# A change to a kernel

A Trainium2 kernel in raw Bass for eight cores. Each change is traced through the code before it is run; then its result is given, and at the end why.

## The inputs

From the reference program:

~~~python
kernel_name = 'mk_conv_seq_d2_conv_nchw64_r2_8c1685'
~~~

The reference program's inputs, by name, type and shape, before any split over the cores:

~~~text
x: float32 [32, 32, 32, 32]
L0_conv_pe_g: float32 [32]
L0_conv_pe_b: float32 [32]
L0_conv_norm1_g: float32 [2, 32]
L0_conv_norm1_b: float32 [2, 32]
L0_conv_qkv_w: float32 [2, 32, 96]
L0_conv_qkv_b: float32 [2, 96]
L0_conv_proj_w: float32 [2, 32, 32]
L0_conv_proj_b: float32 [2, 32]
L0_conv_rpb: float32 [2, 225, 8]
L0_conv_norm2_g: float32 [2, 32]
L0_conv_norm2_b: float32 [2, 32]
L0_conv_fc1_w: float32 [2, 32, 64]
L0_conv_fc1_b: float32 [2, 64]
L0_conv_fc2_w: float32 [2, 64, 32]
L0_conv_fc2_b: float32 [2, 32]
L1_conv_Wg: float32 [16, 32]
L1_conv_bg: float32 [16]
L1_conv_Wz: float32 [32, 16]
L1_conv_bz: float32 [32]
~~~

## The kernel

This version passes the check below. Parts that the changes do not touch are left out, as marked.

~~~python
from contextlib import ExitStack
import numpy as np
import concourse.bass as bass
from concourse import mybir
F32 = mybir.dt.float32
F32R = mybir.dt.float32r
ACT = mybir.ActivationFunctionType
ALU = mybir.AluOpType
AX_X = mybir.AxisListType.X
P = 128
CORES = 8
C, SIDE = 32, 32
QUAD = P // C
IMGS = QUAD
TOK = SIDE * SIDE
WS, SHIFT, NH = 8, 4, 8
# ... lines 17 to 24 left out
UNITS0 = (SIDE // WS) * (SIDE // (2 * WS))
# ... lines 26 to 81 left out
def beside(cols):
# ... lines 83 to 86 left out
    return np.concatenate(list(cols.values()), 1), spans
# ... lines 88 to 119 left out
def build(nc, x, consts, spans, weights, places, biases, out):
    ctx = ExitStack()
    with ctx:
# ... lines 123 to 126 left out
        ps = ctx.enter_context(nc.psum_tensor("ps", [P, 8, HALF], F32))
        xa = sb("xa", [P, TOK])
        xb = sb("xb", [P, TOK])
# ... lines 130 to 184 left out
        hn = sb("hn", [P, TOK])
# ... lines 186 to 201 left out
        p_set, p_mask, s_onehot, s_ind, s_gw, s_bq0 = [sem(n) for n in (
            "p_set", "p_mask", "s_onehot", "s_ind", "s_gw", "s_bq0")]
# ... lines 204 to 206 left out
        s_wset, s_gain, s_lvl, s_level, s_byr = [sem(n) for n in "s_wset s_gain s_lvl s_level s_byr".split()]
        (s_cen, s_al, s_sq, s_var, s_ln, s_rstd, s_norm, s_aff, s_f1, s_gelu, s_half, s_f2, s_mres) = [
            [sem(f"s_{n}{h}") for h in range(HALVES)]
            for n in "cen al sq var ln rstd norm aff f1 gelu half f2 mres".split()]
        (a_hs, a_qk, a_v, a_q32, a_k32, a_qm, a_kb, a_qx, a_vx, a_mx, a_red, a_mt, a_mxx, a_s, a_exp,
         a_pv, a_nd, a_den, a_ld, a_rden, a_ots, a_pr, a_res, a_kbd) = [sem("a_" + n) for n in (
             "hs qk v q32 k32 qm kb qx vx mx red mt mxx s exp pv nd den ld rden ots pr res kbd".split())]
        (n_hi, n_lo, n_mx, n_red, n_m8, n_mt, n_cr, n_g, n_gv, n_s, n_exp, n_pv, n_y, n_z, n_nd, n_rcp, n_tmp,
         n_res, n_zero) = [sem("n_" + n) for n in (
             "hi lo mx red m8 mt cr g gv s exp pv y z nd rcp tmp res zero".split())]
# ... lines 217 to 221 left out
        def after(eng, signal, count):
            if count > 0:
                eng.wait_ge(signal, count)
# ... lines 225 to 238 left out
        def centred(pe, n, h, src):
            for j in range(QUAD):
                at = quarter(n, h, j)
                for i in range(QUAD):
                    r = slice(C * i, C * i + C)
                    mm = nc.tensor.matmul(centres[C * j:C * j + C, i], centre[r, r], src[r, at:at + P], start=True, stop=True)
            mm.then_inc(s_cen[h], 1)
        def variances(pe, n, h):
            pe.wait_ge(s_sq[h], n + 1)
            for i in range(QUAD):
                for j in range(QUAD):
                    r = slice(C * j, C * j + C)
                    mm = nc.tensor.matmul(spreads[C * i:C * i + C, j], share[r], sq[r, h, i * P:(i + 1) * P],
                                          start=True, stop=True)
            mm.then_inc(s_var[h], 1)
# ... lines 254 to 260 left out
        def centred_pairs(pe, n, h, src):
            for c in range(2):
                for j in range(QUAD):
                    at = quarter(n, h, j)
                    for i in (2 * c, 2 * c + 1):
                        r = slice(C * i, C * i + C)
                        mm = nc.tensor.matmul(ps[C * j:C * j + C, 2 + i % 2, P * c:P * c + P], centre[r, r], src[r, at:at + P],
# ... lines 268 to 286 left out
        def logs_pairs(act, n, h):
            act.wait_ge(s_var[h], n + 1)
            nc.scalar.activation(lnv[:, h].rearrange("p (c b t) -> p c b t", c=2, b=2), two_banks(2 * P), ACT.Ln,
                                 bias=const("eps")).then_inc(s_ln[h], 1)
        def aligned(h):
            return ps[:, 2 + h, :]
        def centred_aligned(pe, h):
            nc.tensor.matmul(aligned(h), centre, half_cols(xa, h), start=True, stop=True).then_inc(s_al[h], 1)
        def keep_clock(bank, n):
            for _ in range(n):
                nc.tensor.matmul(ps[:, bank, 0:P], centre, centre, start=True, stop=True)
        def squares(act, n, h):
            act.wait_ge(s_cen[h], n + 1)
            nc.scalar.activation(sq[:, h].rearrange("p (i t) -> p i t", i=QUAD), centres, ACT.Square).then_inc(s_sq[h], 1)
        def logs(act, n, h):
            act.wait_ge(s_var[h], n + 1)
            nc.scalar.activation(lnv[:, h].rearrange("p (j t) -> p j t", j=QUAD), spreads, ACT.Ln,
                                 bias=const("eps")).then_inc(s_ln[h], 1)
        def reciprocals(act, n, h):
            act.wait_ge(s_ln[h], n + 1)
            after(act, s_norm[h], n)
            nc.scalar.activation(rs[:, h], lnv[:, h], ACT.Exp, scale=-0.5).then_inc(s_rstd[h], 1)
        def deviations(act, n, h):
            logs(act, n, h)
            reciprocals(act, n, h)
        def normalised(dve, n, h, src, dst):
            dve.wait_ge(s_rstd[h], n + 1)
            at = quarter(n, h, 0)
            count = min(HALF, TOK - at)
            for first, to, size in ((at, 0, count), (0, count, HALF - count)):
                if size:
                    o = slice(h * HALF + to, h * HALF + to + size)
                    op = nc.vector.tensor_tensor(dst[:, o], src[:, first:first + size], rs[:, h, to:to + size], ALU.mult)
            op.then_inc(s_norm[h], 1)
        def embedded(dve, h):
            dve.wait_ge(s_al[h], 1)
            dve.wait_ge(s_rstd[h], 1)
            nc.vector.scalar_tensor_tensor(half_cols(xa, h), aligned(h), v("pe_g"), rs[:, h], ALU.mult, ALU.mult)\
                .then_inc(s_norm[h], 1)
            dve.wait_ge(s_norm[h], 1)
            nc.vector.tensor_scalar(half_cols(xa, h), half_cols(xa, h), v("pe_b"), None, ALU.add).then_inc(s_aff[h], 1)
# ... lines 328 to 334 left out
        def expand(pe, blk, h):
            pe.wait_ge(s_norm[h], 2 * blk + 3)
            for i in range(QUAD):
                for f in range(2):
                    r, o = slice(C * i, C * i + C), C * ((i + f) % QUAD)
                    at = 3 * C + C * f
                    mm = nc.tensor.matmul(hidden(h, f)[o:o + C], level[r, blk, at:at + C], half_cols(hn, h)[r],
                                          start=True, stop=True)
            mm.then_inc(s_f1[h], 1)
# ... lines 344 to 347 left out
        def contract(pe, blk, h):
            pe.wait_ge(s_gelu[h], 2 * blk + 2)
            for first in range(2):
                for i in range(QUAD):
                    for part in range(2):
                        f = (first + part) % 2
                        g = C * ((i + f) % QUAD)
                        mm = nc.tensor.matmul(folded(blk, h)[C * i:C * i + C, part], v(f"r2{blk}")[g:g + C, C * f:C * f + C],
                                              ge[g:g + C, h, f, part * (HALF // 2):(part + 1) * (HALF // 2)],
                                              start=(first == 0), stop=(first == 1))
                if first == 0:
                    mm.then_inc(s_half[h], 1)
                    pe.wait_ge(s_half[h], blk + 1)
            mm.then_inc(s_f2[h], 1)
        def mlp_residual(dve, blk, h):
            dve.wait_ge(s_f2[h], blk + 1)
            if blk == 1:
                for part in range(2):
                    at = (h * HALF + part * (HALF // 2) + SHIFT * SIDE) % TOK
                    pieces = [(at, 0, min(HALF // 2, TOK - at))]
                    if at + HALF // 2 > TOK:
                        pieces.append((0, TOK - at, at + HALF // 2 - TOK))
                    for first, to, size in pieces:
                        own = xb[:, first:first + size]
                        op = nc.vector.scalar_tensor_tensor(own, folded(blk, h)[:, part, to:to + size], v("f2b1"), own, ALU.add, ALU.add)
                op.then_inc(s_mres[h], 1)
                return
            for part in range(2):
                o = slice(h * HALF + part * (HALF // 2), h * HALF + (part + 1) * (HALF // 2))
                bank, from_rows, to_rows = [t.rearrange("p (y x) -> p y x", x=SIDE) for t in (folded(blk, h)[:, part], xa[:, o], xb[:, o])]
                for x0, x1, tx in ((SHIFT, SIDE, 0), (0, SHIFT, SIDE - SHIFT)):
                    op = nc.vector.scalar_tensor_tensor(to_rows[:, :, tx:tx + x1 - x0], bank[:, :, x0:x1], v("f2b0"),
                                                        from_rows[:, :, x0:x1], ALU.add, ALU.add)
            op.then_inc(s_mres[h], 1)
# ... lines 382 to 394 left out
        def last_of_block(u):
            return u % UNITS0 == UNITS0 - 1
# ... lines 397 to 399 left out
            return ps[:, bank, at:at + P].rearrange("p (w n) -> p w n", w=2)
        def masked_kind(u):
            if u < UNITS0:
                return None
            it, k = divmod(u % UNITS0, 2)
            return (1, 2)[k] if it == SIDE // WS - 1 else (None, 0)[k]
        def bias_query_loads(u):
            return 16 * ((0, 0) if u < UNITS0 else (2, 4) if u < 2 * UNITS0 - 2 else (4, 8))[u % 2]
        def pairs(tile, b, a):
# ... lines 409 to 415 stand in the diff
            def values(u, b, keyed):
                pe.wait_ge(a_hs, u + 1)
                pe.wait_ge(a_k32, keyed)
# ... lines 419 to 426 stand in the diff
                pe.wait_ge(a_hs, u + 1)
                after(pe, a_k32, u)
                after(pe, a_qx, u)
                after(pe, a_vx, u if u <= u0 + 1 or u == late_tokens else u - 1)
                after(pe, a_res, u - 3 if u == end - 1 else u - 4)
                nc.tensor.matmul(ps[:, 0, 0:P], wq[:, blk].rearrange("p i c -> p (i c)"), hs[:, u % 3, :], start=True, stop=True)
                nc.tensor.matmul(ps[:, 0, 2 * P:3 * P], wk[:, blk].rearrange("p i c -> p (i c)"), hs[:, u % 3, :],
                                 start=True, stop=True).then_inc(a_qk, 1)
            def max_scores(u, b, at):
                t = TILES[at]
                if at == 0:
                    pe.wait_ge(a_qm, u + 1)
                    pe.wait_ge(a_kb, 2 * u + 1)
                    after(pe, s_biask[b], bias_query_loads(u))
                if at == 0 and u < 2:
                    pe.wait_ge(s_bk0[b], 32)
                if at == 2:
                    pe.wait_ge(a_kb, 2 * u + 2)
                    if u == u0:
                        pe.wait_ge(a_kbd, blk + 1)
                after(pe, a_red, 4 * u + at - 1)
                nc.tensor.matmul(ps[:, 2 + at % 2, :], qm[:, b, t].rearrange("p j n -> p (j n)"),
                                 kbx[:, b, t].rearrange("p h m -> p (h m)"), start=True, stop=True).then_inc(a_mx, 1)
            def exp_scores(u, b, within):
                pe.wait_ge(a_k32, u + 1)
                pe.wait_ge(a_qx, u + 1)
                after(pe, a_exp, 4 * u)
# ... lines 454 to 474 left out
            def sums(u, b):
                pe.wait_ge(a_exp, 4 * u + 4)
# ... lines 477 to 481 left out
                        for g in range(4):
                            h = 2 * g + e
                            mm = nc.tensor.matmul(po[32 * g:32 * g + 32, WTOK * i:WTOK * i + WTOK], vx[:, b, i, h, :],
                                                  ex[:, b, i, WTOK * h:WTOK * h + WTOK], start=(e == 0), stop=(e == 1))
                mm.then_inc(a_pv, 1)
            def denominators(u, b):
                pe.wait_ge(a_nd, u + 1)
                nc.tensor.matmul(pdn, const("shift"), nd[:, b].rearrange("p i n -> p (i n)"),
                                 start=True, stop=True).then_inc(a_den, 1)
# ... lines 491 to 496 stand in the diff
                    for i in range(IMGS):
                        mm = nc.tensor.matmul(ppr(u)[C * i:C * i + C, w, :], wp[:, blk, w, :], ots[:, b, i, :],
                                              start=True, stop=True)
                mm.then_inc(a_pr, 1)
            def first_half_norm(part):
                if part == 0:
                    pe.wait_ge(a_res, u0 + n // 2)
                    pe.wait_ge(a_mxx, end - 1)
# ... lines 505 to 510 stand in the diff
                    centred_pairs(pe, 3, 1, xb)
                else:
# ... lines 513 to 518 stand in the diff
            ahead(1)
            max_scores(u0, 0, 2)
            max_scores(u0, 0, 3)
            queries_keys(u0 + 1, 1)
            ahead(2)
            for u in range(u0, end):
                b = u % 2
                late = u >= end - 3
# ... lines 527 to 532 stand in the diff
                    exp_scores(u, b, lambda part: None)
                if late:
                    pe.wait_ge(a_qx, min(u + 2, end))
                    project(u - 2, b, u + 1)
# ... lines 537 to 543 stand in the diff
                    pe.wait_ge(s_ln[0], mlp + 1)
                if waiting:
# ... lines 546 to 559 stand in the diff
                sums(u, b)
                if waiting:
                    queries_keys(u + 2, b)
                if u - 2 >= u0 and not late:
                    project(u - 2, b, min(u + 2, end))
# ... lines 565 to 582 stand in the diff
            def queries(u, b):
                act.wait_ge(a_qk, u + 1)
                after(act, a_qm, u - 1)
                after(act, a_qx, u - 1)
                nc.scalar.activation(q32[:, b], pq, ACT.Identity, bias=fold(blk, 0)).then_inc(a_q32, 1)
            def keys(u, b):
                after(act, a_s, 4 * u - 4)
                after(act, a_kb, 2 * u - 2)
                if u == u0 + 2:
                    act.wait_ge(a_kbd, blk + 1)
                nc.scalar.activation(k32[:, b], pk, ACT.Identity, bias=fold(blk, 1)).then_inc(a_k32, 1)
# ... lines 594 to 601 left out
            def exps(u, b, i):
                after(act, a_pv, u - 1)
                act.wait_ge(a_s, 4 * u + i + 1)
                nc.scalar.activation(ex[:, b, i, :], ps[:, EXP_BANKS[i], :], ACT.Exp).then_inc(a_exp, 1)
            def values(u, b):
                act.wait_ge(a_v, u + 1)
                after(act, a_pv, u - 1)
                if u == u0:
                    act.wait_ge(a_qx, u + 1)
                for w in range(2):
                    r = slice(64 * w, 64 * w + 64)
                    for e in range(2):
                        at = 8 * e + HD * w
                        op = nc.scalar.activation(
                            vx[r, b].rearrange("p i (g e) c -> p i g e c", e=2)[:, :, :, e, at:at + HD],
                            pvv[r, :, :, e], ACT.Copy)
                op.then_inc(a_vx, 1)
            def sums_copy(u, b):
# ... lines 620 to 629 stand in the diff
                    .then_inc(a_rden, 1)
            queries(u0, 0)
            keys(u0, 0)
            max_queries(u0, 0)
            ahead(0)
            values(u0, 0)
            ahead(1)
            queries(u0 + 1, 1)
            keys(u0 + 1, 1)
            max_queries(u0 + 1, 1)
# ... lines 640 to 642 left out
            for u in range(u0, end):
                b = u % 2
                waiting = blk == 1 and u == u0
                if u == end - 2:
                    squares_pairs(act, mlp, 0)
                if waiting:
                    squares_pairs(act, 3, 1)
                for i in range(IMGS):
                    if i == 2 and u == end - 2:
                        logs_pairs(act, mlp, 0)
                    if i == 2 and waiting:
                        logs_pairs(act, 3, 1)
                    exps(u, b, i)
                if u == end - 2:
# ... lines 657 to 672 stand in the diff
                    max_queries(u + 2, b)
                if u == end - 2:
                    for f in range(2):
# ... lines 676 to 686 stand in the diff
            end = u0 + n
            def first_keys(u):
                dve.wait_ge(a_k32, u + 1)
                after(dve, a_mx, 4 * u)
                r = slice(64, P)
                for w in range(2):
                    op = nc.vector.scalar_tensor_tensor(
                        pairs(kbx, 0, 1)[r, w], pk[r, w].unsqueeze(1).broadcast_to([64, NH, WTOK]), fold(blk, 1)[r],
                        head8[r].unsqueeze(2).broadcast_to([64, NH, WTOK]), ALU.add, ALU.mult)
                op.then_inc(a_kbd, 1)
            def spread(u, b):
                dve.wait_ge(a_k32, u + 1)
# ... lines 699 to 722 left out
            def residual(u):
                it, b = divmod(u - u0, 2)
                dve.wait_ge(a_pr, u + 1)
                for w in range(2):
                    window = ppr(u)[:, w, :].rearrange("p (r s) -> p r s", s=WS)
                    for r, count, y in strip(blk, it):
                        at = rows[:, y:y + count, 16 * b + 8 * w:16 * b + 8 * w + 8]
                        op = nc.vector.scalar_tensor_tensor(at, window[:, r:r + count], fold(blk, 3), at,
                                                            ALU.add, ALU.add)
                op.then_inc(a_res, 1)
            first_keys(u0)
            spread(u0, 0)
            ahead(0)
            for at in range(4):
                maxima(u0, 0, at)
            max_spread(u0, 0)
            ahead(1)
            for u in range(u0, end):
                b = u % 2
                if u0 <= u - 3 and u < end - 2:
# ... lines 743 to 748 stand in the diff
                    for at in range(4):
                        if u == end - 2 and at == 3:
                            normalised(dve, mlp, 0, tokens, hn)
                        maxima(u + 1, 1 - b, at)
                        if u == u0 and at == 0:
                            ahead(2)
# ... lines 755 to 771 stand in the diff
            def stage(u, it, keyed):
                pool.wait_ge(s_norm[half_of(blk, u)], norm + 1)
                pool.wait_ge(a_kb, keyed)
                after(pool, a_qk, u - 2)
                after(pool, a_v, u - 2)
                x = 16 * (u % 2)
                for w in range(2):
                    window = hs[:, u % 3, 64 * w:64 * w + 64].rearrange("p (r s) -> p r s", s=WS)
                    for r, count, y in strip(blk, it):
                        op = nc.gpsimd.tensor_copy(window[:, r:r + count],
                                                   rows[:, y:y + count, x + 8 * w:x + 8 * w + 8])
                op.then_inc(a_hs, 1)
            def spread(u, b, staged):
                pool.wait_ge(a_k32, u + 1)
                after(pool, a_mx, 4 * u - 4)
                pool.wait_ge(a_hs, staged)
                after(pool, a_ots, u - 3)
                for a in range(1 if u == u0 else 2):
                    r = slice(64 * a, 64 * a + 64)
                    nc.gpsimd.tensor_tensor(
                        pairs(kbx, b, a)[r], k32[r, b].unsqueeze(2).broadcast_to([64, 2, NH, WTOK]),
                        head8[r].unsqueeze(1).unsqueeze(3).broadcast_to([64, 2, NH, WTOK]), ALU.mult)\
                        .then_inc(a_kb, 2 if u == u0 else 1)
            def normalise(u, b, spreads):
                pool.wait_ge(a_kb, 2 * spreads)
                pool.wait_ge(a_rden, u + 1)
                pool.wait_ge(a_nd, u + 1)
                nc.gpsimd.tensor_tensor(ots[:, b], nd[:, b], rden[:, b], ALU.mult).then_inc(a_ots, 1)
# ... lines 800 to 808 left out
            def unit(i, k, inside):
# ... lines 810 to 818 left out
                else:
                    pool.wait_ge(a_kb, keyed)
                between(u - u0)
# ... lines 822 to 864 left out
        def weights_pool(pool, blk):
            own = img4.unsqueeze(2).broadcast_to([P, QUAD, C])
            pool.wait_ge(s_level, blk + 1)
            for n, w in enumerate((wq, wk, wv)):
                op = nc.gpsimd.tensor_tensor(w[:, blk], level[:, blk, C * n:C * n + C].unsqueeze(1).broadcast_to([P, QUAD, C]),
                                             own, ALU.mult)
            op.then_inc(s_wset, 1)
# ... lines 872 to 911 left out
        def bias_high(act, blk):
            act.wait_ge(s_byk[blk], 32)
            nc.scalar.activation(bst[:, blk], byk[:, blk], ACT.Copy).then_inc(s_byhi, 1)
        def bias_low(dve, blk):
            dve.wait_ge(s_byhi, blk + 1)
            nc.vector.tensor_tensor(bst[64:P, blk], byk[64:P, blk], bst[64:P, blk].bitcast(F32), ALU.subtract).then_inc(s_bst, 1)
# ... lines 918 to 933 left out
        def value_weights(pool):
            pool_settle(pool, nc.gpsimd.tensor_tensor(wg1[:], v("wg"), const("gone"), ALU.add))
            pool_settle(pool, nc.gpsimd.tensor_copy(wghi[:], wg1[:]))
            pool_settle(pool, nc.gpsimd.tensor_tensor(wglo[:], wg1[:], wghi[:].bitcast(F32), ALU.subtract))
            gp = const("gpart")
            nc.gpsimd.tensor_scalar(wgt[:], wghi[:].bitcast(F32), gp[:, 0:1], 0.0, ALU.mult, ALU.add)
            pool_settle(pool, nc.gpsimd.tensor_scalar(wgu[:], wglo[:].bitcast(F32), gp[:, 1:2], 0.0, ALU.mult, ALU.add))
            nc.gpsimd.tensor_tensor(gw[:], wgt[:], wgu[:], ALU.add).then_inc(s_gw, 1)
        def split(dve, h):
            dve.wait_ge(s_mres[h], 2)
            for first, count, to in turned(h):
                at = h * HALF + to
                op = nc.vector.tensor_copy(hi4[:, at:at + count], xb[:, first:first + count])
            op.then_inc(n_hi, 1)
            dve.wait_ge(n_hi, h + 1)
            for first, count, to in turned(h):
                at = h * HALF + to
                op = nc.vector.tensor_tensor(lo4[:, at:at + count], xb[:, first:first + count],
                                             hi4[:, at:at + count].bitcast(F32), ALU.subtract)
            op.then_inc(n_lo, 1)
        BLOCKS = TOK // P
        PARTS = HALVES * IMGS
        LEAD = 16
        SCORES = BLOCKS * PARTS
        QUEUED = BLOCKS // 2
        ROWS_AT, VALUES_AT = 10, 12
        SUMS_LAG, COPY_AT, FINISH_AT = 3, 11, 14
        STEPS = SCORES + LEAD + FINISH_AT + 4
        py = ps[:, 6, :]
# ... lines 963 to 965 left out
        AHEAD = QUEUED
# ... lines 967 to 969 left out
        def one_of(step, every, count):
            i, rest = divmod(step, every)
# ... lines 972 to 975 left out
        def first_operands(copy, h, which, signal):
            at = slice(h * HALF, (h + 1) * HALF)
            for dst, n, part in which:
                op = copy(dst[C * n:C * n + C, 0, at], part[0:C, at].bitcast(F32))
            op.then_inc(signal, 1)
        def nl_tensor(pe):
            def max_scores(m):
                i, s = divmod(m, 2 * BLOCKS)
                if s == 0:
                    pe.wait_ge(n_ops[i], OPERANDS)
                if m in (AHEAD, BLOCKS):
                    for signal in n_first:
                        pe.wait_ge(signal, 1 + m // BLOCKS)
                after(pe, n_red, m - 2)
                scores(ps[:, m % 3, :], lop[0:P - 1], rop[0:P - 1], i, *block_and_half(m)).then_inc(n_mx, 1)
            def max_scores_ahead(m):
                max_scores(m)
# ... lines 993 to 998 left out
            def values(i):
                pe.wait_ge(n_cr, 2 * i + 1)
                for m in range(BLOCKS):
                    mm = nc.tensor.matmul(pg[:, m, :], lop[:, i, m * P:(m + 1) * P], gw[:], start=True, stop=True)
                mm.then_inc(n_g, 1)
            def exp_scores(e):
                u, nb = divmod(e, BLOCKS)
                if nb == 0:
                    pe.wait_ge(n_c[u], 16)
                after(pe, n_exp, e - 2)
                scores(ps[:, 3 + e % 3, :], lop, rop, u // 2, nb, u % 2).then_inc(n_s, 1)
# ... lines 1010 to 1030 left out
            def rest():
                for step in range(STEPS):
                    e = step - LEAD
                    if AHEAD <= step < SCORES:
                        max_scores(step)
                    if AHEAD <= step < LEAD:
                        keep_clock(3, 1)
                    if 0 <= e < SCORES:
                        exp_scores(e)
                    if (q := one_of(e - SUMS_LAG - QUEUED + 1, QUEUED, 2 * PARTS)) is not None:
                        sums(q // 2, q % 2)
                    if (u := one_of(step - ROWS_AT, BLOCKS, PARTS)) is not None:
                        max_rows(u)
                    if (i := one_of(step - VALUES_AT, 2 * BLOCKS, IMGS)) is not None:
                        values(i)
                    if (u := one_of(e - FINISH_AT, BLOCKS, PARTS)) is not None:
                        finish(u)
            return max_scores_ahead, rest
# ... lines 1049 to 1055 left out
        def nl_vector(dve):
# ... lines 1057 to 1069 left out
            def invert_sums(u, part):
                at = part * P // 2
                if part == 0:
                    dve.wait_ge(n_nd, u + 1)
                    after(dve, n_tmp, u - 1)
                nc.vector.reciprocal(rcp[:, u % 2, at:at + P // 2], nd2[:, u % 2, P + at:P + at + P // 2])\
                    .then_inc(n_rcp, 1)
# ... lines 1077 to 1079 left out
                nc.vector.reciprocal(rcp[:, u % 2, :], pden).then_inc(n_rcp, 1)
                dve.wait_ge(n_rcp, 2 * u + 1)
                dve.wait_ge(n_res, u)
                nc.vector.tensor_tensor(tmp[:, u % 2, :], pnum, rcp[:, u % 2, :], ALU.mult).then_inc(n_tmp, 1)
                dve.wait_ge(n_tmp, u + 1)
                dve.wait_ge(n_xq[u], 16 * QUAD)
                dve.wait_ge(n_out[u % 2], 16 * QUAD * (u // 2))
                add_tokens(nc.vector, u).then_inc(n_res, 1)
            def rest():
                split(dve, 1)
# ... lines 1090 to 1096 stand in the diff
                        if (u := one_of(step - LEAD - FINISH_AT - 1 - 2 * part, BLOCKS, PARTS - 1)) is not None:
                            invert_sums(u, part)
                finish_last(PARTS - 1)
            return maxima, rest
        def nl_scalar(act):
            def shift_rows(u):
                act.wait_ge(n_mt, u + 1)
                nc.scalar.activation(cr[:, u % 2, :], pm, ACT.Copy).then_inc(n_cr, 1)
            def copy_values(i):
                act.wait_ge(n_g, i + 1)
# ... lines 1107 to 1117 left out
            for part in ((rop, 0, hi4), (rop, 1, hi4)), ((lop, 0, hi4),):
                first_operands(lambda out, at: nc.scalar.activation(out, at, ACT.Copy), 1, part, n_first[1])
            for step in range(STEPS):
                e = step - LEAD
# ... lines 1122 to 1125 left out
                if (u := one_of(step - ROWS_AT, BLOCKS, PARTS)) is not None:
                    shift_rows(u)
                if (i := one_of(step - VALUES_AT, 2 * BLOCKS, IMGS)) is not None:
# ... lines 1129 to 1148 left out
        def nl_sync(sp):
            def operands(i, at=slice(0, TOK)):
                r = slice(C * i, C * i + C)
                for dst, parts in ((lop, (hi4, lo4, hi4)), (rop, (hi4, hi4, lo4))):
                    for n, part in enumerate(parts):
                        sp.dma_start(dst[C * n:C * n + C, i, at].bitcast(F32), part[r, at].bitcast(F32)).then_inc(n_ops[i], 16)
# ... lines 1155 to 1159 left out
            def beside(u):
                i = u // 2
                for q in range(QUAD):
                    y = image_rows(u, q)
                    sp.dma_start(xq[C * q:C * q + C, u, :], xb[C * i:C * i + C, y * SIDE:y * SIDE + P]).then_inc(n_xq[u], 16)
# ... lines 1165 to 1188 left out
        TOTAL = 2 * UNITS0
# ... lines 1190 to 1194 left out
        def _(sp):
# ... lines 1196 to 1210 left out
            sp.wait_ge(a_mx, 4 * UNITS0)
# ... lines 1212 to 1221 left out
            for n in range(2):
                sp.wait_ge(n_out[n], 16 * QUAD * PARTS // 2)
        @block.gpsimd
        def _(pool):
            pool_settle(pool, attention_zeros(pool))
            pool.wait_ge(s_const, CONST_LOADED)
            pool.wait_ge(s_wts, 16)
            for blk in range(2):
                gains(pool, blk)
            bias_by_query(pool)
# ... lines 1232 to 1237 stand in the diff
                pool.wait_ge(s_late, 16)
                pool.wait_ge(a_kb, 2 * UNITS0)
                pool.wait_ge(a_hs, UNITS0)
                pool.wait_ge(a_ots, u - 1)
                for n, kind in enumerate(((PLAIN, RIGHT), (BELOW, BOTH))[u - (UNITS0 - 2)]):
# ... lines 1243 to 1254 stand in the diff
                    pool.wait_ge(a_kb, 2 * min(UNITS0 + u + 3, 2 * UNITS0))
                    pool.wait_ge(a_hs, min(UNITS0 + u + 4, 2 * UNITS0))
                    pool.wait_ge(a_ots, UNITS0 + max(u - 1, 0))
                    nc.gpsimd.memset(tile[0][3 * C:P, i].bitcast(F32), tile[1]).then_inc(n_zero, 1)
                    pool.wait_ge(n_zero, u + 1)
            att_pool(pool, UNITS0, UNITS0, xa, 3, rows_beside)
            nl_pool(pool)
        @block.tensor
        def _(pe):
            pe.wait_ge(s_const, CONST_LOADED)
            keep_clock(1, 2)
            pe.wait_ge(s_x[0], 16)
            centred(pe, 0, 0, xa)
            keep_clock(1, 1)
            variances(pe, 0, 0)
            centred_aligned(pe, 0)
            pe.wait_ge(s_x[1], 16)
            pe.wait_ge(s_ln[0], 1)
            centred(pe, 0, 1, xa)
# ... lines 1274 to 1276 left out
            centred(pe, 1, 0, xa)
            pe.wait_ge(s_rest, 16)
            fold_tensor(0)
            variances(pe, 1, 0)
            fold_tensor(1)
            pe.wait_ge(s_ln[0], 2)
            variances(pe, 0, 1)
# ... lines 1284 to 1286 left out
            pe.wait_ge(s_wset, 1)
            def first_scores(step):
                if step == 0:
                    pe.wait_ge(s_aff[1], 1)
                    pe.wait_ge(s_ln[1], 1)
                    centred(pe, 1, 1, xa)
                    for blk in range(2):
                        fold_values(pe, blk)
                    keep_clock(2, 2)
                    pe.wait_ge(s_onehot, 1)
                elif step == 1:
                    variances(pe, 1, 1)
                else:
# ... lines 1300 to 1310 stand in the diff
                    keep_clock(1, 4)
                elif step == 1:
                    pe.wait_ge(s_ln[1], 3)
                    expand(pe, 0, 1)
                else:
                    keep_clock(1, 3)
# ... lines 1317 to 1338 stand in the diff
            x_q = x.rearrange("i c h w -> (i c) (h w)")
            for h in range(HALVES):
                act.dma_start(half_cols(xa, h), x_q[:, h * HALF:(h + 1) * HALF]).then_inc(s_x[h], 16)
            for r in range(2):
                act.dma_start(byq[64 * r:64 * r + 64, 0], biases[0, 0]).then_inc(s_bq0, 16)
            table(EXP_AND_LN)
            act.wait_ge(s_const, CONST_LOADED)
            squares(act, 0, 0)
            deviations(act, 0, 0)
            squares(act, 0, 1)
            level_copies(act)
            squares(act, 1, 0)
            deviations(act, 1, 0)
            deviations(act, 0, 1)
            act.wait_ge(s_rest, 16)
            bias_high(act, 0)
            nc.scalar.activation(ind[:], const("ind").rearrange("p (t n) -> p t n", t=4), ACT.Copy).then_inc(s_ind, 1)
            act.wait_ge(s_fold, 1)
            act.wait_ge(s_onehot, 1)
            def first_constants(step):
                if step == 0:
                    squares(act, 1, 1)
# ... lines 1361 to 1372 stand in the diff
                    for f in range(2):
                        gelu(act, 0, 1, f)
                    table(EXP_AND_LN)
            att_scalar(act, UNITS0, UNITS0, 4, second_half)
            squares(act, 4, 1)
            deviations(act, 4, 1)
            table(GELU)
            for f in range(2):
                gelu(act, 1, 1, f)
            table(EXP_AND_LN)
            for h in range(HALVES):
                act.wait_ge(s_mres[h], 2)
            nl_scalar(act)
        @block.vector
        def _(dve):
# ... lines 1388 to 1391 left out
            for blk in range(2):
                fold_vector(dve, blk)
            normalised(dve, 1, 0, xa, xb)
            embedded(dve, 1)
            bias_low(dve, 0)
            def first_folds(step):
                if step == 1:
                    for blk in range(2):
                        fold_last(dve, blk)
# ... lines 1401 to 1420 stand in the diff
    import concourse.bacc as bacc
    from concourse.bass_utils import run_bass_kernel_spmd
    nc = bacc.Bacc("TRN2", target_bir_lowering=False, num_devices=CORES)
    consts, spans = shape_constants()
    repeated = {}
    def give(name, a):
        a = np.ascontiguousarray(a)
        repeated[name] = a
        return nc.dram_tensor(name, a.shape, mybir.dt.from_np(a.dtype), kind="ExternalInput").ap()
# ... lines 1430 to 1441 left out
~~~

## The check

Each version is built for the chip and then run in the instruction-level simulator with its race detector on. The run must end, and the outputs must be finite and agree with the reference within bounds. A version can fail by a data race, a semaphore race, a deadlock, NaN or inf, wrong values, a read of memory that it has not written, or a refusal by the build. The simulator fills memory that was never written with NaN and refuses most reads of bytes that still belong to an earlier tile.

## Change 1, to the kernel above

~~~diff
--- before.py
+++ after.py
@@ -409,7 +409,7 @@
             return tile[:, b].rearrange("p (w a) x n -> p w a x n", a=2)[:, :, a]
         def half_of(blk, u):
             return (u % UNITS0 // 2) // 2 if blk == 0 else min(u % UNITS0 // 2, 1)
-        def att_tensor(pe, u0, n, mlp, ahead, src):
+        def att_tensor(pe, u0, n, mlp, between, ahead, src):
             blk = u0 // n
             end = u0 + n
             late_tokens = u0 + 2 if blk == 1 else None
@@ -419,8 +419,7 @@
                 after(pe, a_vx, u)
                 if u > u0:
                     pe.wait_ge(a_qx, u + 1)
-                if u == end - 1:
-                    pe.wait_ge(a_res, u - 2)
+                    after(pe, a_res, u - 2 if u >= end - 2 else u - 3)
                 nc.tensor.matmul(ps[:, 0, P:2 * P], hs[:, u % 3, :], wv[:, blk].rearrange("p i c -> p (i c)"),
                                  start=True, stop=True).then_inc(a_v, 1)
             def queries_keys(u, b):
@@ -491,6 +490,7 @@
             def project(u, b, valued):
                 pe.wait_ge(a_ots, u + 1)
                 pe.wait_ge(a_vx, valued)
+                pe.wait_ge(a_k32, min(valued + 1, end))
                 if not last_of_block(u):
                     after(pe, a_res, u)
                 for w in range(2):
@@ -505,6 +505,9 @@
                     centred_pairs(pe, mlp, 0, src)
                 else:
                     variances_pairs(pe, mlp, 0)
+            def first_half_contract(part):
+                if part == 1:
+                    contract(pe, blk, 0)
             def second_half_norm(part):
                 if part == 0:
                     pe.wait_ge(s_mres[1], 1)
@@ -513,6 +516,7 @@
                     variances_pairs(pe, 3, 1)
             values(u0, 0, u0)
             queries_keys(u0, 0)
+            between()
             ahead(0)
             max_scores(u0, 0, 0)
             max_scores(u0, 0, 1)
@@ -527,6 +531,8 @@
                 waiting = late_tokens is not None and u == u0
                 if u == end - 2:
                     exp_scores(u, b, first_half_norm)
+                elif u == end - 1:
+                    exp_scores(u, b, first_half_contract)
                 elif waiting:
                     exp_scores(u, b, second_half_norm)
                 else:
@@ -537,7 +543,9 @@
                 if u == end - 1:
                     denominators(u - 1, 1 - b)
                     if blk == 0:
-                        contract(pe, blk, 0)
+                        pe.wait_ge(a_exp, 4 * end)
+                        pe.wait_ge(s_mres[0], 1)
+                        centred(pe, 3, 0, xb)
                     sums(u, b)
                     break
                 if u == end - 2:
@@ -546,14 +554,14 @@
                     pe.wait_ge(s_ln[1], 4)
                 max_scores(u + 1, 1 - b, 0)
                 max_scores(u + 1, 1 - b, 1)
+                values(u + 1, 1 - b, u + 2)
                 if u + 2 < end and not waiting:
                     queries_keys(u + 2, b)
-                max_scores(u + 1, 1 - b, 2)
                 if u == 1:
                     pe.wait_ge(s_late, 16)
                 if u > u0:
                     denominators(u - 1, 1 - b)
-                values(u + 1, 1 - b, u + 2 if waiting else min(u + 3, end))
+                max_scores(u + 1, 1 - b, 2)
                 max_scores(u + 1, 1 - b, 3)
                 if blk == 0 and u == u0:
                     pe.wait_ge(s_fold, FOLDED)
@@ -565,18 +573,11 @@
                 if u == end - 2:
                     pe.wait_ge(a_red, 4 * end)
                     expand(pe, blk, 0)
-            project(end - 2, 0, end)
-            if blk == 0:
-                pe.wait_ge(s_mres[0], 1)
-                centred(pe, 3, 0, xb)
-            denominators(end - 1, 1)
             if blk == 0:
                 variances(pe, 3, 0)
-            else:
-                contract(pe, blk, 0)
-            project(end - 1, 1, end)
-            if blk == 0:
-                keep_clock(3, 2)
+            project(end - 2, 0, end)
+            denominators(end - 1, 1)
+            return lambda: project(end - 1, 1, end)
         def att_scalar(act, u0, n, mlp, ahead):
             blk = u0 // n
             end = u0 + n
@@ -620,10 +621,11 @@
                 act.wait_ge(a_pv, u + 1)
                 after(act, a_ots, u - 1)
                 nc.scalar.activation(nd[:, b].rearrange("p i n -> p (i n)"), po, ACT.Copy).then_inc(a_nd, 1)
-            def invert_sums(u, b):
+            def sums_logs(u, b):
                 act.wait_ge(a_den, u + 1)
                 after(act, a_rden, u)
                 nc.scalar.activation(lden[:], pdn, ACT.Ln).then_inc(a_ld, 1)
+            def invert_sums(u, b):
                 act.wait_ge(a_ld, u + 1)
                 after(act, a_ots, u - 1)
                 nc.scalar.activation(rden[:, b].rearrange("p i n -> p (i n)"), lden[:], ACT.Exp, scale=-1.0)\
@@ -657,16 +659,22 @@
                     reciprocals(act, mlp, 0)
                 if waiting:
                     reciprocals(act, 3, 1)
+                if u > u0:
+                    sums_logs(u - 1, 1 - b)
+                if u + 1 < end:
+                    if u + 2 < end and not waiting:
+                        act.wait_ge(a_qk, u + 3)
+                    values(u + 1, 1 - b)
                 if u + 2 < end and not waiting:
                     staged(u + 2, b)
                 if u > u0:
                     invert_sums(u - 1, 1 - b)
-                if u + 1 < end:
-                    values(u + 1, 1 - b)
                 if u + 2 < end and not waiting:
                     max_queries(u + 2, b)
                 if u == end - 2:
                     table(GELU)
+                if blk == 0 and u == end - 1:
+                    squares(act, 3, 0)
                 sums_copy(u, b)
                 if waiting:
                     staged(u + 2, b)
@@ -676,11 +684,11 @@
                         gelu(act, blk, 0, f)
                     table(EXP_AND_LN)
             if blk == 0:
-                bias_high(act, 1)
-                squares(act, 3, 0)
+                deviations(act, 3, 0)
+            sums_logs(end - 1, 1)
             invert_sums(end - 1, 1)
             if blk == 0:
-                deviations(act, 3, 0)
+                bias_high(act, 1)
         def att_vector(dve, u0, n, tokens, mlp, ahead):
             rows = tokens[:].rearrange("p (y x) -> p y x", x=SIDE)
             blk = u0 // n
@@ -743,6 +751,10 @@
                     residual(u - 3)
                 if u + 1 < end:
                     spread(u + 1, 1 - b)
+                if u == end - 1:
+                    mlp_residual(dve, blk, 0)
+                    if blk == 1:
+                        split(dve, 0)
                 if u >= end - 3:
                     residual(u - 2)
                 if u + 1 < end:
@@ -755,17 +767,14 @@
                     max_spread(u + 1, 1 - b)
                 if u == u0:
                     ahead(3)
+            residual(end - 2)
             if blk == 0:
-                mlp_residual(dve, blk, 0)
-            residual(end - 2)
+                normalised(dve, 3, 0, xb, xa)
             dve.wait_ge(a_rden, end)
             dve.wait_ge(a_nd, end)
             dve.wait_ge(a_ots, end - 1)
             nc.vector.tensor_tensor(ots[:, 1], nd[:, 1], rden[:, 1], ALU.mult).then_inc(a_ots, 1)
             residual(end - 1)
-            if blk == 1:
-                mlp_residual(dve, blk, 0)
-                split(dve, 0)
         def att_pool(pool, u0, n, normed, norm, between):
             rows = normed[:].rearrange("p (y x) -> p y x", x=SIDE)
             blk = u0 // n
@@ -1090,7 +1099,7 @@
                 dve.wait_ge(n_lo, 2)
                 for part in ((rop, 2, lo4),), ((lop, 1, lo4), (lop, 2, hi4)):
                     first_operands(nc.vector.tensor_copy, 1, part, n_first[0])
-                for step in range(AHEAD - 1, STEPS):
+                for step in range(AHEAD, STEPS):
                     if step < SCORES:
                         maxima(step)
                     for part in range(2):
@@ -1232,6 +1241,10 @@
             pool.wait_ge(s_rest, 16)
             weights_pool(pool, 0)
             def between(u):
+                if u == 3:
+                    pool.wait_ge(a_kb, 2 * (u + 3))
+                    weights_pool(pool, 1)
+                    pool.wait_ge(s_wset, 2)
                 if u < UNITS0 - 2:
                     return
                 pool.wait_ge(s_bm, 32)
@@ -1243,12 +1256,9 @@
                     bias_masked(kind).then_inc(p_mask, 1)
                     pool.wait_ge(p_mask, 2 * (u - (UNITS0 - 2)) + n + 1)
                 if u == UNITS0 - 1:
-                    weights_pool(pool, 1)
-                    pool.wait_ge(s_wset, 2)
+                    value_weights(pool)
+                    pool.wait_ge(s_gw, 1)
             att_pool(pool, 0, UNITS0, xb, 1, between)
-            pool.wait_ge(a_ots, UNITS0)
-            value_weights(pool)
-            pool.wait_ge(s_gw, 1)
             def rows_beside(u):
                 tile, i = ((lop, 1.0), (rop, 0.0))[u % 2], u // 2
                 if i < IMGS:
@@ -1300,11 +1310,14 @@
                     pe.wait_ge(s_ind, 1)
                     pe.wait_ge(s_bst, 1)
                     pe.wait_ge(s_ln[1], 2)
-            att_tensor(pe, 0, UNITS0, 2, first_scores, xa)
-            pe.wait_ge(a_res, UNITS0)
-            pe.wait_ge(s_ln[0], 4)
-            centred(pe, 2, 1, xa)
+            last_projection = att_tensor(pe, 0, UNITS0, 2, lambda: None, first_scores, xa)
             pe.wait_ge(s_wset, 2)
+            def first_end():
+                last_projection()
+                keep_clock(3, 2)
+                pe.wait_ge(a_res, UNITS0)
+                pe.wait_ge(s_ln[0], 4)
+                centred(pe, 2, 1, xa)
             def second_half(step):
                 if step == 0:
                     variances(pe, 2, 1)
@@ -1317,22 +1330,24 @@
                     pe.wait_ge(a_mxx, UNITS0 + 1)
                     contract(pe, 0, 1)
                     pe.wait_ge(s_bst, 2)
-            att_tensor(pe, UNITS0, UNITS0, 4, second_half, xb)
+            last_projection = att_tensor(pe, UNITS0, UNITS0, 4, first_end, second_half, xb)
+            last_projection()
             pe.wait_ge(a_res, 2 * UNITS0)
             centred(pe, 4, 1, xb)
-            keep_clock(0, 1)
-            variances(pe, 4, 1)
-            keep_clock(0, 3)
-            pe.wait_ge(s_ln[1], 5)
-            expand(pe, 1, 1)
             pe.wait_ge(n_zero, 2 * IMGS)
             pe.wait_ge(s_gw, 1)
             max_scores_ahead, rest = nl_tensor(pe)
-            for m in range(AHEAD - 1):
-                max_scores_ahead(m)
+            max_scores_ahead(0)
+            max_scores_ahead(1)
+            variances(pe, 4, 1)
+            max_scores_ahead(2)
+            max_scores_ahead(3)
+            keep_clock(3, 2)
+            pe.wait_ge(s_ln[1], 5)
+            expand(pe, 1, 1)
+            keep_clock(3, 3)
             contract(pe, 1, 1)
-            max_scores_ahead(AHEAD - 1)
-            keep_clock(3, 10)
+            keep_clock(3, 7)
             rest()
         @block.scalar
         def _(act):
@@ -1361,12 +1376,12 @@
                 else:
                     deviations(act, 1, 1)
             att_scalar(act, 0, UNITS0, 2, first_constants)
-            squares(act, 2, 1)
             act.wait_ge(s_late, 16)
             nc.scalar.activation(cls[:], const("cls"), ACT.Copy)
             nc.scalar.activation(off[:], const("off").rearrange("p (t n) -> p t n", t=3), ACT.Copy)
             def second_half(step):
                 if step == 0:
+                    squares(act, 2, 1)
                     deviations(act, 2, 1)
                 else:
                     table(GELU)
@@ -1401,20 +1416,20 @@
                 elif step == 3:
                     normalised(dve, 1, 1, xa, xb)
             att_vector(dve, 0, UNITS0, xa, 2, first_folds)
-            normalised(dve, 3, 0, xb, xa)
-            bias_low(dve, 1)
             def second_half(step):
                 if step == 0:
                     normalised(dve, 2, 1, xa, hn)
                 elif step == 1:
+                    bias_low(dve, 1)
                     mlp_residual(dve, 0, 1)
                 elif step == 2:
                     normalised(dve, 3, 1, xb, xa)
             att_vector(dve, UNITS0, UNITS0, xb, 4, second_half)
-            normalised(dve, 4, 1, xb, hn)
             maxima_ahead, rest = nl_vector(dve)
             for m in range(AHEAD - 1):
                 maxima_ahead(m)
+            normalised(dve, 4, 1, xb, hn)
+            maxima_ahead(AHEAD - 1)
             mlp_residual(dve, 1, 1)
             rest()
 def kernel(**inputs):
~~~

### Trace

1. Hunks in order.
- `att_tensor` gains `between`. `values` waits on a_res for every u > u0.
- `project` gains a wait on a_k32.
- `first_half_contract` puts `contract(pe, blk, 0)` inside the last unit's `exp_scores`. `between()` runs after `queries_keys(u0, 0)`.
- `centred(pe, 3, 0, xb)` moves before the last `sums`. `values(u + 1)` moves ahead of `queries_keys(u + 2)`, and `max_scores(…, 2)` moves later. `variances(pe, 3, 0)` comes before `project(end - 2)`. The last projection is returned as a lambda.
- ACT: `sums_logs` is split from `invert_sums`, `values` moves earlier behind a wait a_qk >= u+3, `squares(3,0)` moves into the loop, and `bias_high(1)` moves last.
- DVE: `mlp_residual(blk,0)` and `split(0)` move into unit end-1, and `normalised(3,0)` moves before the last ots product.
- Non-local part: maxima AHEAD-1 leaves `rest` and is called directly.
- Pool: `weights_pool(1)` moves to between(3), `value_weights` to between(7).
- Main streams: `first_end`, `squares(2,1)` and `bias_low(1)` move, and the four ahead scores interleave with `variances(4,1)` and `expand(1,1)`.

2. Can PE overwrite bank 0 while ACT reads values? At a middle unit u=3, PE issues values(4) (a_v=5), then queries_keys(5) (a_qk=6), both in bank 0. ACT waits `act.wait_ge(a_qk, u + 3)` = 6 before values(4), so PE's bank 0 writes have ended. The next bank 0 write is project(1), which waits a_vx >= 5 and, newly, a_k32 >= 6. That covers values(4) and keys(5). At the waiting unit u=8, ACT does not wait for a_qk, but queries_keys(10) has u == late_tokens and waits a_vx >= 10, which is values(9) complete. At u=end-2 no queries_keys follows.

3. Can PE write bank 0 while DVE reads a projection? values(4) waits a_res >= 1. The projection from iteration 2 is project(0), so one residual suffices. At u=end-3=5, project(3) comes first, and values(6) waits a_res >= 4, residual 3 included. At u=6, project(4) precedes values(7), which waits a_res >= 5. The counts follow the last projection each time.

4. Do these waits form a cycle? DVE at u=3 starts with residual(0), which needs a_pr from PE iteration 2. At u=5 it runs residual(2), spread(6), residual(3) before maxima, and project(3) is before PE's values(6). For u=6, residual(4) follows project(4). All producers precede.
values(u+1) needs a_qx >= u+2 ahead of max_scores(u+1, 2). Would a_qx need all four maxima? The old queries_keys(u+2) already waited `after(pe, a_qx, u)` with that same number before max_scores(…, 2), and that code ran to its end, so the count does not depend on it.

5. ACT order within u=3: sums_logs(2) waits a_den >= 3. PE reaches denominators(2) after values(4) and queries_keys(5). Their ACT needs are a_vx >= 4 and a_k32 >= 5, both finished in ACT iteration 2. The a_qk wait is met by the same PE run. `lden` is single, and `after(act, a_rden, u)` guards its rewrite. No cycle.

6. Last unit, block 0, u=7. ACT finished gelu(0,0) in iteration 6, before exps(7), so contract in `exp_scores` can proceed. Gelu needs expand(0,0), which waits a_red >= 32, and DVE reads those maxima in iteration 6. DVE then runs mlp_residual(0,0) on s_f2[0] >= 1, then residual(5), which project(5) feeds. PE waits a_exp >= 32 and s_mres[0] >= 1, then centred(3,0). ACT squares(3,0) takes s_cen[0] >= 4, and sums(7) follows for sums_copy. No engine waits on a later item of its own queue.

7. Does variances(3,0) collide with sums_copy(7), since it no longer follows an a_nd wait? It waits only on s_sq. The bank definitions of `centres`, `spreads` and `po` are left out. Printed uses narrow them: keep_clock(1,1) ran while ACT read centres, centred_aligned(0) writes bank 2 while spreads may be read, the old keep_clock(0,3) and keep_clock(3,2) ran during logs. So spreads avoids 0, 2 and 3, and the a_exp wait fits the exponent banks. The bank of `po` is not printed; nothing visible places it there.

8. folded(blk, 0) in block 1: contract(1,0) once followed denominators(15) and now runs during exponents. The function takes blk, and its lines are left out. For blk 0 the old contract already ran while exps could be reading; for blk 1 this rests on unseen lines. It stays a residual risk.

9. Block boundary. Does values(8) overwrite bank 0 during residual(6)? `values` has no a_res wait at u0. It waits a_hs >= 9. Pool stage(8) waits s_norm[0] >= 4, and DVE increments that in normalised(3,0), placed after residual(6) in its strict FIFO. That closes it. Does residual(7) deadlock? It needs last_projection, behind queries_keys(8), which needs normalised(3,0), now before residual(7). This holds.
Does project(7) touch bank 0 while ACT reads queries(8)? The last unit skips the a_res wait, so ppr(7) likely lies apart from ppr(6); its line is left out.

10. Data overlap. normalised(3,0) writes xa half 0. residual(7) changes rows 24 to 31, in half 1, and centred(2,1) reads half 1. mlp_residual(0,0) writes xb half 0, which stages 0 to 3 alone read. In block 1 it covers xb[128:640], rows 4 to 19; residuals 13 to 15 touch rows 20 to 31 and 0 to 3. split(0) waits s_mres[0] >= 2.

11. Pool. between(3) waits a_kb >= 12. rows_beside(3) waits 2*(8+6), the same offset, so that count is reachable there. weights_pool(1) writes slot 1 only, and `pe.wait_ge(s_wset, 2)` precedes values(8). value_weights settles each dependent step, and s_gw >= 1 is still waited for by PE.

12. Biases: bias_high(1) precedes bias_low(1), which waits s_byhi >= 2. DVE runs it in step 1 before mlp_residual(0,1). PE waits s_bst >= 2 in its step 2, after contract(0,1), which needs nothing from bias_low. ACT squares(2,1) waits s_cen[1] >= 3, given in first_end before PE's ahead(0). No cycle.

13. Tail. AHEAD is 4. PE does scores 0 and 1, variances, then 2 and 3 with n_red >= 1. DVE does maxima 0 to 2, normalised(4,1), maxima 3, mlp_residual, then `range(AHEAD, STEPS)`: each maximum once. Scores use banks 0, 1, 2, 0. a_res >= 16 clears earlier readers. keep_clock(3,3) runs during gelu(1,1): is hidden(1, f) in bank 3? After expand(0,1), max_scores(8,0,2) and (…,3) wrote banks 2 and 3 without a gelu wait, so hidden(1, f) lies elsewhere.

14. Weighing: the counts agree at first, middle and last trips, and no cycle appears. The riskiest new access is values(8) writing bank 0 beside residual(6), closed by stage(8)'s `pool.wait_ge(s_norm[…], norm + 1)` behind normalised(3,0). The unseen folded(1,0) and po banks would give a bank conflict if wrong. The forecast is a pass.

Verdict before the run: it passes the check (chance of passing: 80 in 100).

### Result

The version passed the check.

## Why change 1 passed

A near version failed with a data race:

~~~text
PsumBankConflict: PSUM bank conflict (core 0): Activation READ(ps) and the earlier PE WRITE(ps) both use PSUM bank 0, partitions 0-31, and nothing orders them: the earlier instruction is PE instruction #217 and engine Activation is only synchronized with PE instructions through #215.
Prior Instruction I-866 :  PE Matmult out=[dt.float32@ps_set+256:[[4096, 128], [1, 128]]] in=[dt.float32@hs_set+256:[[384, 128], [1, 128]], dt.float32@wk_set:[[256, 128], [1, 128]]] start_tensor_calc=True stop_tensor_calc=True tile_size=(128, 128) tile_position=(0, 0)  update:S[a_qk]++1
[cut]
~~~

From that version to this one:

~~~diff
--- before.py
+++ after.py
@@ -491,4 +491,5 @@
                 pe.wait_ge(a_ots, u + 1)
                 pe.wait_ge(a_vx, valued)
+                pe.wait_ge(a_k32, min(valued + 1, end))
                 if not last_of_block(u):
                     after(pe, a_res, u)
@@ -662,4 +663,6 @@
                     sums_logs(u - 1, 1 - b)
                 if u + 1 < end:
+                    if u + 2 < end and not waiting:
+                        act.wait_ge(a_qk, u + 3)
                     values(u + 1, 1 - b)
                 if u + 2 < end and not waiting:
~~~

The easiest break is PSUM bank 0. PE now issues `values(u + 1, 1 - b, u + 2)` before `queries_keys(u + 2, b)`, so ACT's wait `act.wait_ge(a_v, u + 1)` no longer implies that the query and key matmuls have ended. In the kernel before the change PE issued them before the value matmul, and their completion came with a_v. At u=3, ACT may read values(4) while queries_keys(5) writes the same bank. `act.wait_ge(a_qk, u + 3)`, here 6, closes that.

The near version lacks this wait. Its message shows it: an ACT read of bank 0 after a PE matmul from `wk` into `ps` that updates `a_qk`, with nothing ordering them. The only ACT wait that the repair adds stands in front of the value copy, so that copy is the read; #215 fits the value matmul, two before the key matmul #217.

The other added line covers the reverse side. ACT now copies values before keys, so a_vx says nothing of keys(u+2). `pe.wait_ge(a_k32, min(valued + 1, end))` holds project until keys(5) has been read. What happens without that line alone is not run.

The rule is stated by the PSUM page and enforced by the message: two engines on one bank and quadrant must be ordered, whatever the columns. On trn2 such a collision raises an error and corrupts reads.

The trace in hindsight. The forecast was right. Step 2 decided it: it counted a_qk = 6, a_vx >= 5 and a_k32 >= 6 correctly and named both added waits. Step 13 is false where it says "then 2 and 3 with n_red >= 1": `after(pe, n_red, m - 2)` gives 0 for score 2, so no wait, and 1 only for score 3. Step 1 overstates `values`: in block 0 the count given to `after` is zero or less for units 1 to 3, so those calls wait for no residual. Step 4's argument about a_qx from queries_keys does not cover u=8, where that call follows sums; the result settles it in the simulator. Steps 7 and 8 left the banks of po and folded(1, 0) open, and step 9 that of ppr(7); the run reported no conflict there. Step 10 gave rows of strip, whose lines are left out. Step 14 ranked values(8) above the access that the near version actually broke.

To carry over. When matmuls or copies that share a PSUM bank are reordered on one queue, list every other-engine access that was covered only by a later instruction's semaphore, and check that each is still ordered, in both directions.
